# A change to a kernel

A Trainium2 kernel in raw Bass. Each change is traced through the code before it is run; then its result is given, and at the end why.

## The reference

~~~python
import numpy as np
import jax
import jax.numpy as jnp
def _softmax(x, axis=-1):
    return jax.nn.softmax(x, axis=axis)
def _gelu(x):
    return jax.nn.gelu(x, approximate=True)
def _silu(x):
    return jax.nn.silu(x)
def _sigmoid(x):
    return jax.nn.sigmoid(x)
def _layernorm(x, axis=-1, eps=1e-05):
    m = jnp.mean(x, axis=axis, keepdims=True)
    v = jnp.var(x, axis=axis, keepdims=True)
    return (x - m) / jnp.sqrt(v + eps)
def _scatter_add(tgt, idx, src, axis=0):
    return tgt.at[idx].add(src)
def _segment_sum(src, seg, n):
    return jax.ops.segment_sum(src, seg, n)
kernel_name = 'mk_prb_d1_jaxref_r4_cf94fd'
def setup_inputs(seed: int=0):
    np.random.seed(seed)
    _w = jnp.asarray
    def _L0_attn_setup():
        import jax, jax.numpy as jnp
        import numpy as np
        N_HEAD = 16
        CHUNK = 128
        def _phi(x):
            return jax.nn.elu(x) + 1.0
        def _causal_linear_attn(qp, kp, v):
            B, H, T, D = qp.shape
            NC = T // CHUNK
            def to_chunks(a):
                return a.reshape(B, H, NC, CHUNK, D).transpose(2, 0, 1, 3, 4)
            qc, kc, vc = (to_chunks(qp), to_chunks(kp), to_chunks(v))
            mask = jnp.tril(jnp.ones((CHUNK, CHUNK), dtype=bool))
            def step(carry, blk):
                S, z = carry
                q_c, k_c, v_c = blk
                scores = jnp.einsum('bhcd,bhkd->bhck', q_c, k_c)
                scores = jnp.where(mask, scores, 0.0)
                num = jnp.einsum('bhck,bhke->bhce', scores, v_c) + jnp.einsum('bhcd,bhde->bhce', q_c, S)
                den = scores.sum(-1) + jnp.einsum('bhcd,bhd->bhc', q_c, z)
                S = S + jnp.einsum('bhkd,bhke->bhde', k_c, v_c)
                z = z + k_c.sum(axis=2)
                return ((S, z), (num, den))
            S0 = jnp.zeros((B, H, D, D), dtype=qp.dtype)
            z0 = jnp.zeros((B, H, D), dtype=qp.dtype)
            _, (num, den) = jax.lax.scan(step, (S0, z0), (qc, kc, vc))
            y = num / (den[..., None] + 1e-06)
            y = y.transpose(1, 2, 0, 3, 4).reshape(B, H, T, D)
            return y
        key = jax.random.key(seed)
        k1, k2, k3 = jax.random.split(key, 3)
        B, T, E = (4, 512, 256)
        x = jax.random.normal(k1, (B, T, E), dtype=jnp.float32)
        w_attn = jax.random.normal(k2, (3 * E, E), dtype=jnp.float32) * 0.02
        w_proj = jax.random.normal(k3, (E, E), dtype=jnp.float32) * 0.02
        return {'x': x, 'w_attn': w_attn, 'w_proj': w_proj}
    _L0_attn_in = _L0_attn_setup()
    def _L0_ffn_setup():
        import jax, jax.numpy as jnp
        import numpy as np
        D_MODEL = 256
        D_FF = 1024
        NUM_EXPERTS = 8
        key = jax.random.key(seed)
        ks = jax.random.split(key, 8)
        scale_in = 1.0 / np.sqrt(D_MODEL)
        scale_ff = 1.0 / np.sqrt(D_FF)
        x = jax.random.normal(ks[0], (4, 512, D_MODEL), dtype=jnp.float32)
        gate_w = jax.random.uniform(ks[1], (NUM_EXPERTS, D_MODEL), jnp.float32, -scale_in, scale_in)
        gate_b = jax.random.uniform(ks[2], (NUM_EXPERTS,), jnp.float32, -scale_in, scale_in)
        expert_bias = jnp.zeros((NUM_EXPERTS,), dtype=jnp.float32)
        w1 = jax.random.uniform(ks[3], (NUM_EXPERTS, D_MODEL, D_FF), jnp.float32, -scale_in, scale_in)
        b1 = jax.random.uniform(ks[4], (NUM_EXPERTS, D_FF), jnp.float32, -scale_in, scale_in)
        w2 = jax.random.uniform(ks[5], (NUM_EXPERTS, D_FF, D_MODEL), jnp.float32, -scale_ff, scale_ff)
        b2 = jax.random.uniform(ks[6], (NUM_EXPERTS, D_MODEL), jnp.float32, -scale_ff, scale_ff)
        return {'x': x, 'gate_w': gate_w, 'gate_b': gate_b, 'expert_bias': expert_bias, 'w1': w1, 'b1': b1, 'w2': w2, 'b2': b2}
    _L0_ffn_in = _L0_ffn_setup()
    _d = {'L0_attn_x': _L0_attn_in['x'], 'L0_attn_w_attn': _L0_attn_in['w_attn'], 'L0_attn_w_proj': _L0_attn_in['w_proj'], 'L0_ffn_gate_w': _L0_ffn_in['gate_w'], 'L0_ffn_gate_b': _L0_ffn_in['gate_b'], 'L0_ffn_expert_bias': _L0_ffn_in['expert_bias'], 'L0_ffn_w1': _L0_ffn_in['w1'], 'L0_ffn_b1': _L0_ffn_in['b1'], 'L0_ffn_w2': _L0_ffn_in['w2'], 'L0_ffn_b2': _L0_ffn_in['b2']}
    _x0 = _d['L0_attn_x']
    _d['L0_attn_x'] = jax.random.normal(jax.random.fold_in(jax.random.key(seed), 1), (4, 1024, 256), dtype=_x0.dtype)
    del _x0
    return _d
def reference(L0_attn_x, L0_attn_w_attn, L0_attn_w_proj, L0_ffn_gate_w, L0_ffn_gate_b, L0_ffn_expert_bias, L0_ffn_w1, L0_ffn_b1, L0_ffn_w2, L0_ffn_b2):
    def _L0_attn_ref(x, w_attn, w_proj):
        import jax, jax.numpy as jnp
        import numpy as np
        N_HEAD = 16
        CHUNK = 128
        def _phi(x):
            return jax.nn.elu(x) + 1.0
        def _causal_linear_attn(qp, kp, v):
            B, H, T, D = qp.shape
            NC = T // CHUNK
            def to_chunks(a):
                return a.reshape(B, H, NC, CHUNK, D).transpose(2, 0, 1, 3, 4)
            qc, kc, vc = (to_chunks(qp), to_chunks(kp), to_chunks(v))
            mask = jnp.tril(jnp.ones((CHUNK, CHUNK), dtype=bool))
            def step(carry, blk):
                S, z = carry
                q_c, k_c, v_c = blk
                scores = jnp.einsum('bhcd,bhkd->bhck', q_c, k_c)
                scores = jnp.where(mask, scores, 0.0)
                num = jnp.einsum('bhck,bhke->bhce', scores, v_c) + jnp.einsum('bhcd,bhde->bhce', q_c, S)
                den = scores.sum(-1) + jnp.einsum('bhcd,bhd->bhc', q_c, z)
                S = S + jnp.einsum('bhkd,bhke->bhde', k_c, v_c)
                z = z + k_c.sum(axis=2)
                return ((S, z), (num, den))
            S0 = jnp.zeros((B, H, D, D), dtype=qp.dtype)
            z0 = jnp.zeros((B, H, D), dtype=qp.dtype)
            _, (num, den) = jax.lax.scan(step, (S0, z0), (qc, kc, vc))
            y = num / (den[..., None] + 1e-06)
            y = y.transpose(1, 2, 0, 3, 4).reshape(B, H, T, D)
            return y
        B, T, E = x.shape
        H = N_HEAD
        D = E // H
        qkv = x @ w_attn.T
        q, k, v = jnp.split(qkv, 3, axis=2)
        def heads(a):
            return a.reshape(B, T, H, D).transpose(0, 2, 1, 3)
        y = _causal_linear_attn(_phi(heads(q)), _phi(heads(k)), heads(v))
        y = y.transpose(0, 2, 1, 3).reshape(B, T, E)
        return y @ w_proj.T
    def _L0_ffn_ref(x, gate_w, gate_b, expert_bias, w1, b1, w2, b2):
        import jax, jax.numpy as jnp
        import numpy as np
        D_MODEL = 256
        D_FF = 1024
        NUM_EXPERTS = 8
        gate_logits = jnp.einsum('bsd,ed->bse', x, gate_w) + gate_b + expert_bias
        top_idx = jnp.argmax(gate_logits, axis=-1)
        out = jnp.zeros_like(x)
        for e in range(NUM_EXPERTS):
            mask = (top_idx == e)[..., None].astype(x.dtype)
            h = jax.nn.relu(jnp.einsum('bsd,df->bsf', x, w1[e]) + b1[e])
            y = jnp.einsum('bsf,fd->bsd', h, w2[e]) + b2[e]
            out = out + mask * y
        return out
    x = L0_attn_x
    xn = _layernorm(x, axis=-1)
    x = x + _L0_attn_ref(xn, L0_attn_w_attn, L0_attn_w_proj) + _L0_ffn_ref(xn, L0_ffn_gate_w, L0_ffn_gate_b, L0_ffn_expert_bias, L0_ffn_w1, L0_ffn_b1, L0_ffn_w2, L0_ffn_b2)
    return x
_drawn_inputs = setup_inputs
def setup_inputs(seed=0):
    import zlib
    import numpy as np
    out = dict(_drawn_inputs(seed))
    spreads = {'L0_ffn_expert_bias': (0.0, 0.1)}
    factors = {'L0_attn_w_attn': 6.716, 'L0_attn_w_proj': 6.563, 'L0_ffn_b1': 3.975, 'L0_ffn_b2': 3.165}
    for name, (base, spread) in spreads.items():
        noise = np.random.default_rng([zlib.crc32(name.encode()), seed]).standard_normal(out[name].shape)
        drawn = base * np.exp(spread * noise) if base else spread * noise
        out[name] = jnp.asarray(drawn.astype(out[name].dtype))
    for name, factor in factors.items():
        out[name] = (out[name] * factor).astype(out[name].dtype)
    return out
~~~

## The kernel

This version passes the check below. Parts that the changes do not touch are left out, as marked.

~~~python
from contextlib import ExitStack
import concourse.bass as bass
from concourse import mybir
F32 = mybir.dt.float32
F16 = mybir.dt.float16
BF16 = mybir.dt.bfloat16
I32 = mybir.dt.int32
ALU = mybir.AluOpType
ACT = mybir.ActivationFunctionType
X_AX = mybir.AxisListType.X
B, T, D = 4, 1024, 256
NT = B * T
NC = NT // 128
CPB = T // 128
H = 16
E = 8
F = 1024
NS = NT // 128 + E - 1
XSH = 10
R = 8
LAG = 12
NR = 8
NRT = 20
# ... lines 24 to 30 stand in the diff
    def up(self):
        self.n += 1
        return self.sem
def on(c):
    return 0 <= c < NC
def n_inter(c):
    return c - c // CPB
def n_state(c):
    return c + 1 - (c + 1) // CPB
def program(nc, x, wall, wp, gb, eb, w1, b1, w2, b2, cst, cst2, tri, out):
    ctx = ExitStack()
    with ctx:
        def sb(name, shape, dt):
            return ctx.enter_context(nc.sbuf_tensor(name, shape, dt))
        def sem(name):
            return ctx.enter_context(nc.semaphore(name))
        PS = [ctx.enter_context(nc.psum_tensor(f"ps{i}", [128, 512], F32)) for i in range(8)]
        W = sb("W", [128, E * 8192], F16)
# ... lines 49 to 54 left out
        L = sb("L", [128, NC, E], F32)
        GBE = sb("GBE", [128, 2, E], F32)
# ... lines 57 to 62 left out
        tri16 = sb("tri16", [128, 128], BF16)
        one16 = sb("one16", [128, 128], BF16)
# ... lines 65 to 82 left out
        def ar(a, n, dt=F32):
            v = AR[:, a:a + n]
            return v if dt == F32 else v.bitcast(dt)
        def cc(a, n, p=128):
            return CT[0:p, a:a + n]
        def sv(i):
            return SV[:, i:i + 1].bitcast(F32)
        QK = [ar(512 * i, 512) for i in range(2)]
        QM = [ar(2048 + 512 * i, 512).rearrange("p (g o n) -> p g o n", g=2, o=2) for i in range(2)]
        S32 = [ar(3072 + 512 * i, 512) for i in range(4)]
        KT32 = [ar(5120 + 256 * i, 256) for i in range(2)]
        YT1 = ar(5632, 512)
        Y32 = ar(6144, 256)
        YT2 = ar(6400, 256)
        XN = ar(6656, 256)
        V32 = [ar(6912 + 512 * i, 512).rearrange("p (h e) -> p h e", h=16) for i in range(2)]
        T32 = ar(7936, 512).rearrange("p (g h e) -> p g h e", g=2, h=8)
        WPF = ar(8448, 512).rearrange("p (k n) -> p k n", k=2)
        X16 = [t[:, 0:256].bitcast(F16) for t in XR]
        WF = ar(0, 1552).rearrange("p (k n) -> p k n", k=2)
        SQ = ar(1552, 1552).rearrange("p (k n) -> p k n", k=2)
        ONF = ar(3200, 128)
        ON2 = ar(1552, 128)[0:2, :]
        TRI = ar(3328, 128)
        ID32 = cc(C_ID, 128)
        PSC = [PS[i] for i in (2, 3, 4, 7)]
        PMX = PS[1][0:2, 264:392]
        PMA = PS[1][:, 392:394]
        PBX = PS[7][0:8, 0:128]
        PBA = PS[7][:, 128:136]
        PX = PS[0][:, 256:512].bitcast(F16)
# ... lines 114 to 139 stand in the diff
        wt = cc(C_WT, 8)
        NG = 4
        XG = [ar(i * 512, 512) for i in range(NG)]
        B2 = ar(2048, 2048)
        OUT = [ar(4096 + i * 256, 256) for i in range(3)]
        RB = [ar(4864 + i * 256, 256) for i in range(3)]
        es, es8, ids = (ar(6656 + i * NS, NS, I32) for i in range(3))
        XT16 = [ar(6144 + i * 256, 256, F16) for i in range(2)]
        H32 = [ST[:, i * 512:(i + 1) * 512] for i in range(2)]
        HH = [ST[:, 2048 + i * 256:2304 + i * 256].bitcast(F16) for i in range(4)]
        HL2 = [ST[:, 3072 + i * 256:3328 + i * 256].bitcast(F16) for i in range(4)]
# ... lines 151 to 154 left out
        def bc(ap, n):
            return ap.rearrange("p (c o) -> p c o", o=1).broadcast_to((128, ap.shape[1], n))
        def bm(ap, n):
            return ap.rearrange("p (o c) -> p o c", o=1).broadcast_to((128, n, ap.shape[1]))
# ... lines 159 to 163 left out
        def weights(n):
            ex, i, q = n // 8, n % 8 // 4, n % 4
            src = staged(n, 1)
            if i == 0:
                o = ex * 8192 + q * 512
                return src, W[:, o:o + 512], W[:, o + 2048:o + 2560]
# ... lines 170 to 175 stand in the diff
                tile[0:1, s:s + n], engines=(engine,), min_val=0, max_val=(E - 1) * unit,
                skip_runtime_bounds_check_because="a slot's expert is a sum of E - 1 comparisons, each 0 or 1")
            return {s + i: v[i] for i in range(n)}
        d_x = [sem(f"d_x{i}") for i in range(R)]
        d_scr = [sem(f"d_scr{i}") for i in range(R)]
        d_wall, d_wp, d_cst, d_tri, d_small, d_cst2, d_b2 = (
            sem(n) for n in ("d_wall", "d_wp", "d_cst", "d_tri", "d_small", "d_cst2", "d_b2"))
        d_wm = [sem(f"d_wm{i}") for i in range(4)]
        d_ws = [sem(f"d_ws{i}") for i in range(4)]
        d_gat = [sem(f"d_gat{i}") for i in range(NG)]
        d_sca = [sem(f"d_sca{i}") for i in range(3)]
        p_ones, p_id, p_one16, p_tri, p_v32 = (sem(n) for n in ("p_ones", "p_id", "p_one16", "p_tri", "p_v32"))
        t_bmx, v_bmd, t_bma, v_eb1 = (sem(n) for n in ("t_bmx", "v_bmd", "t_bma", "v_eb1"))
        v_sq, t_sq, v_sv, a_wa, v_wa, v_bm = (sem(n) for n in ("v_sq", "t_sq", "v_sv", "a_wa", "v_wa", "v_bm"))
        names = ("sums", "na", "nn", "nb", "xh", "xl", "xt", "xTc", "qk", "relu", "exp", "phi", "km", "sc", "pv", "ktr", "kt",
                 "vg", "vh", "lg", "in", "st", "t32", "y1", "yt1", "y", "yt2", "y2", "pr", "res")
        S = {n: sem(f"s_{n}") for n in names}
# ... lines 193 to 200 stand in the diff
        def sync(e):
            def load_x(c):
                if c >= R:
                    e.wait_ge(d_scr[c % R], 16 * (c // R))
                e.dma_start(XR[c % R][:, 256:512], xr[c * 128:(c + 1) * 128, :]).then_inc(d_x[c % R], 16)
            def load_max(n):
                if n >= 4:
                    e.wait_ge(v_wmx, n - 3)
# ... lines 209 to 218 left out
            e.dma_start(GBE[:, 0, :], gb).then_inc(d_small, 16)
            e.dma_start(GBE[:, 1, :], eb).then_inc(d_small, 16)
# ... lines 221 to 226 left out
            for c in range(4, R):
# ... lines 228 to 230 left out
            for p in range(NC + 5):
                c = p - 5
                if on(c):
                    e.wait_ge(S["res"], c + 1)
                    e.dma_start(scr[c * 128:(c + 1) * 128, :], XR[c % R][:, :]).then_inc(d_scr[c % R], 16)
# ... lines 236 to 249 stand in the diff
            e.wait_ge(v_sq, 1)
            for n0, n1, bank in ((0, 512, 3), (512, 776, 4)):
                for k in range(2):
# ... lines 253 to 265 left out
            def qk(c):
                e.wait_ge(S["xTc"], c + 1)
                if c == 0:
                    e.wait_ge(v_wa, 1)
                if c >= 1:
                    e.wait_ge(S["kt"], c)
# ... lines 272 to 279 left out
            def vg(c):
                if c >= 1:
                    e.wait_ge(S["lg"], c)
# ... lines 283 to 288 stand in the diff
                        n += 1
                        a = e.matmul(PS[1][:, 0:264], x_part(c, xl_, k), WA[:, wl, k, 512:776],
                                     start=(n == 1), stop=(n == 6))
# ... lines 292 to 297 left out
            def scores(c):
# ... lines 299 to 305 left out
                if c >= 2:
                    e.wait_ge(S["res"], c - 1)
# ... lines 308 to 312 left out
                a.then_inc(S["sc"], 1)
# ... lines 314 to 325 left out
            def pv(c):
                e.wait_ge(S["vh"], c + 1)
# ... lines 328 to 340 left out
                a.then_inc(S["pv"], 1)
            def st(c):
                if c % CPB == CPB - 1:
                    return
                e.wait_ge(S["kt"], c + 1)
                e.wait_ge(S["vh"], c + 1)
# ... lines 347 to 353 left out
            def yt1(c):
# ... lines 355 to 357 left out
                e.wait_ge(s_[0], min(c + 2, NC))
                if c >= 1:
                    e.wait_ge(S["res"], c)
# ... lines 361 to 368 left out
            def pr(c):
                e.wait_ge(S["y2"], c + 1)
                if c == 0:
                    e.wait_ge(d_wp, 16)
                for k in range(2):
# ... lines 374 to 386 stand in the diff
                ex = p // 4 - 1
                e.wait_ge(v_mx, ex + 1)
                e.wait_ge(S["vh"], min(p - 1, NC))
                e.wait_ge(S["lg"], min(p - 1, NC))
                e.transpose(PMX, MX[:, ex, :], ID32).then_inc(t_mx, 1)
            def mxa(p):
# ... lines 393 to 396 left out
                if ex == 0:
                    e.wait_ge(p_one16, 1)
                e.matmul(PMA, ON2, MMD[:, ex, :], start=True, stop=True).then_inc(t_mxa, 1)
            for p in range(NC + 5):
                if on(p - 3):
                    scores(p - 3)
                    st(p - 3)
                if on(p - 2):
                    ktr(p - 2)
# ... lines 406 to 411 stand in the diff
                if on(p - 4):
                    yt1(p - 4)
                if on(p - 3):
# ... lines 415 to 421 left out
                    vg(p - 1)
                if on(p - 4):
# ... lines 424 to 439 stand in the diff
                if s >= 1:
                    e.wait_ge(a_tx, s)
                x16 = XG[s % NG][:, 0:256].bitcast(F16)
# ... lines 443 to 480 left out
            e.wait_ge(v_es, 1)
# ... lines 482 to 493 left out
        def vector(e):
            e.wait_ge(d_wall, 16)
            e.tensor_tensor(SQ, WF, WF, ALU.mult).then_inc(v_sq, 1)
            def sums(c):
                e.wait_ge(d_x[c % R], 16 * (c // R + 1))
                if c >= 1:
                    e.wait_ge(S["na"], c)
                e.bn_stats(st6[:, :], XR[c % R][:, 256:512]).then_inc(S["sums"], 1)
# ... lines 502 to 506 left out
            def nb(c):
# ... lines 508 to 510 left out
                e.tensor_scalar(XN, XR[c % R][:, 256:512], mv[:, c % 4, 0:1],
                                rsn[:, c // 2 % 2, 0, c % 2:c % 2 + 1],
                                ALU.subtract, ALU.mult).then_inc(S["nb"], 1)
# ... lines 514 to 519 left out
            e.tensor_reduce(nv[:, 1:2], PS[4][:, 0:264], X_AX, ALU.max).then_inc(dv.up(), 1)
# ... lines 521 to 545 left out
            def exponent_b1():
# ... lines 547 to 552 left out
                e.tensor_scalar(EB[:, :].bitcast(I32), EB[:, :].bitcast(I32), float(1 << 23), None,
                                ALU.add).then_inc(dv.up(), 1)
                e.wait_ge(dv.sem, dv.n)
            def phi(c):
                e.wait_ge(S["exp"], c + 1)
                e.scalar_tensor_tensor(QK[c % 2], PS[0][:, :], 1.0, QK[c % 2], ALU.min, ALU.add).then_inc(S["phi"], 1)
            def s_mask(c, r):
                e.wait_ge(S["sc"], c + 1)
                if c >= 1:
                    e.wait_ge(S["pv"], c)
                e.tensor_tensor(S32[r].rearrange("p (b n) -> p b n", b=4),
                                PSC[r][:, :].rearrange("p (b n) -> p b n", b=4), msk, ALU.mult).then_inc(s_[r], 1)
            def t32(c):
# ... lines 566 to 568 left out
                if n_inter(c) > 0:
                    e.wait_ge(S["in"], n_inter(c))
                e.tensor_tensor(T32[:, :, :, 0:17], PS[6][:, 0:272].rearrange("p (g h e) -> p g h e", g=2, h=8),
                                mh, ALU.mult).then_inc(S["t32"], 1)
            def y(c):
                o = PS[2][:, :].rearrange("p (h e) -> p h e", h=16)
                d = DN[:, :].rearrange("p (h o) -> p h o", o=1)
                e.wait_ge(S["yt1"], c + 1)
                e.tensor_scalar(d, o[:, :, 16:17], 1e-6, None, ALU.add).then_inc(dv.up(), 1)
                e.wait_ge(dv.sem, dv.n)
                e.reciprocal(DN[:, :], DN[:, :]).then_inc(dv.up(), 1)
                e.wait_ge(dv.sem, dv.n)
                if c >= 1:
                    e.wait_ge(S["yt2"], c)
                e.tensor_tensor(Y32.rearrange("p (h e) -> p h e", h=16), o[:, :, 0:16],
                                d.broadcast_to((128, 16, 16)), ALU.mult).then_inc(S["y"], 1)
            def res(c):
                xb = XR[c % R]
                e.wait_ge(S["pr"], c + 1)
                e.tensor_tensor(xb[:, 256:512], PS[2][:, 256:512], xb[:, 256:512], ALU.add).then_inc(S["res"], 1)
            def w_max(n):
# ... lines 590 to 593 left out
                e.tensor_reduce(MX8[:, n % 8 // 4, n % 4:n % 4 + 1], staged(n, 0), X_AX, ALU.max,
                                apply_absolute_value=True).then_inc(v_wmx, 1)
                if n % 8 == 7:
                    e.wait_ge(v_wmx, n + 1)
                    e.tensor_reduce(MX[:, ex, :], MX8[:, :, :], X_AX, ALU.max).then_inc(v_mx, 1)
            def largest(p):
# ... lines 600 to 603 left out
                e.tensor_reduce(m, PMX, X_AX, ALU.max).then_inc(dv.up(), 1)
                e.wait_ge(dv.sem, dv.n)
                e.tensor_scalar(MMD[:, p // 4 - 1, :], cc(C_ID, 2, 2), m, None, ALU.mult).then_inc(v_mm, 1)
            def scale(p):
# ... lines 608 to 614 left out
                e.tensor_scalar(m.bitcast(I32), m.bitcast(I32), EXP, None, ALU.bitwise_and).then_inc(v_sc, 1)
                e.wait_ge(v_sc, 3 * ex + 2)
                e.tensor_scalar(SC[:, ex, :], m.bitcast(I32), -1.0, 268.0 * 2 ** 23,
                                ALU.mult, ALU.add).then_inc(v_sc, 1)
            def scales_ffn():
                m, u = EM[:, :, :].bitcast(I32), float(1 << 23)
                e.wait_ge(v_sc, 3 * E)
                e.tensor_scalar(m, SC[:, :, :], -1.0, 268 * u, ALU.mult, ALU.add).then_inc(dv.up(), 1)
                e.wait_ge(dv.sem, dv.n)
                e.scalar_tensor_tensor(EH[:, :], m[:, :, 0], 9 * u, EB[:, :].bitcast(I32),
                                       ALU.add, ALU.max).then_inc(dv.up(), 1)
                e.wait_ge(dv.sem, dv.n)
                e.tensor_scalar(SB[:, :], EH[:, :], -1.0, 268 * u, ALU.mult, ALU.add)
                e.scalar_tensor_tensor(TAs[:, :, 0], m[:, :, 0], 117 * u, EH[:, :], ALU.add, ALU.subtract)
                e.scalar_tensor_tensor(TAs[:, :, 1], m[:, :, 1], -155 * u, EH[:, :], ALU.add,
                                       ALU.add).then_inc(dv.up(), 1)
                e.wait_ge(dv.sem, dv.n)
                e.tensor_scalar(TAs[:, :, :], TAs[:, :, :], u, 254 * u, ALU.max, ALU.min)
# ... lines 633 to 703 stand in the diff
                    largest_b1()
                if on(p - 3):
# ... lines 706 to 711 stand in the diff
                if on(p - 3):
                    s_mask(p - 3, 2)
                    s_mask(p - 3, 3)
                    t32(p - 3)
                if on(p) and p > 0:
                    nb(p)
# ... lines 718 to 742 stand in the diff
            e.wait_ge(t_ids, 1)
            pid = PS[1][:, 0:NS]
            e.tensor_scalar(IDZ, pid, 0.0, 2048.0, ALU.is_equal, ALU.mult).then_inc(dv.up(), 1)
            e.wait_ge(dv.sem, dv.n)
            e.scalar_tensor_tensor(IDP, pid, 0.0, IDZ, ALU.is_gt, ALU.subtract).then_inc(dv.up(), 1)
            e.wait_ge(dv.sem, dv.n)
            e.scalar_tensor_tensor(ids[:, :], pid, 2048.0, IDP, ALU.add, ALU.subtract).then_inc(v_ids, 1)
            e.tensor_copy(es[:, :], ESF)
            e.tensor_scalar(es8[:, :], ESF, 8192.0, None, ALU.mult).then_inc(v_es, 1)
# ... lines 752 to 756 left out
            def bias(s, q):
# ... lines 758 to 764 left out
                e.scalar_tensor_tensor(H32[h % 2].rearrange("p (f n) -> p f n", f=4),
                                       PS[h % 4][:, :].rearrange("p (f n) -> p f n", f=4),
                                       TAs[:, :, 0][:, bass.ds(at[s], 1)].bitcast(F32), b,
                                       ALU.mult, ALU.add).then_inc(v_h, 1)
            def low(h):
# ... lines 770 to 775 left out
                e.scalar_tensor_tensor(HL2[h % 4], H32[h % 2], 0.0, HH[h % 4], ALU.max, ALU.subtract).then_inc(v_hl, 1)
            def rest(s):
                if s == 0:
                    e.wait_ge(d_b2, 16)
                e.wait_ge(d_gat[s % NG], 16 * (s // NG + 1))
                if s >= 3:
                    e.wait_ge(v_out, s - 2)
                e.tensor_tensor(RB[s % 3], XG[s % NG][:, 256:512], B2[:, bass.ds(at[s] * 256, 256)],
                                ALU.add).then_inc(v_rb, 1)
            def add_up(s):
# ... lines 786 to 790 left out
                e.scalar_tensor_tensor(OUT[s % 3], PS[4 + s % 2][:, 0:256], ta, RB[s % 3],
                                       ALU.mult, ALU.add).then_inc(dv.up(), 1)
                e.wait_ge(dv.sem, dv.n)
                e.scalar_tensor_tensor(OUT[s % 3], PS[4 + s % 2][:, 256:512], ta, OUT[s % 3],
                                       ALU.mult, ALU.add).then_inc(v_out, 1)
            for s in range(NS + 2):
                if s < NS:
                    if s == 0:
                        e.wait_ge(v_es, 1)
# ... lines 800 to 808 left out
        def scalar(e):
            e.wait_ge(v_sv, 1)
            e.activation(WA[:, 0, :, :], WF, ACT.Copy, scale=sv(0)).then_inc(a_wa, 1)
            def xh(c):
                e.wait_ge(S["nb"], c + 1)
                e.activation(X16[c % R][:, 0:256], XN, ACT.Copy).then_inc(S["xh"], 1)
# ... lines 815 to 819 left out
            def relu(c):
                e.wait_ge(S["qk"], c + 1)
                if c >= 2:
                    e.wait_ge(S["sc"], c - 1)
                if n_inter(c - 2) > 0:
                    e.wait_ge(S["in"], n_inter(c - 2))
# ... lines 826 to 829 left out
            def kt(c):
                e.wait_ge(S["ktr"], c + 1)
                e.wait_ge(S["xt"], min(c + 2, NC))
                if n_state(c - 2) > 0:
                    e.wait_ge(S["st"], n_state(c - 2))
                e.activation(KT32[c % 2], PS[0][:, 0:256], ACT.Copy).then_inc(S["kt"], 1)
            def vh(c):
# ... lines 837 to 839 left out
                if c >= 2:
                    e.wait_ge(S["pv"], c - 1)
                e.activation(V32[c % 2][:, :, 0:16], PS[1][:, 0:256].rearrange("p (h e) -> p h e", h=16), ACT.Copy,
                             scale=sv(1)).then_inc(S["vh"], 1)
            def lg(c):
                e.activation(L[:, c, :], PS[1][:, 256:264], ACT.Copy, scale=sv(1)).then_inc(S["lg"], 1)
            def y1(c):
                e.wait_ge(S["pv"], c + 1)
# ... lines 848 to 855 left out
            def w_hi(n):
                if not 0 <= n < NW:
                    return
                src, hi_, _ = weights(n)
                e.wait_ge(a_wsc, n + 1)
                e.activation(hi_, src, ACT.Copy).then_inc(a_whi, 1)
            def w_scale(n):
                if not 0 <= n < NW:
                    return
                src = staged(n, 1)
                e.wait_ge(v_sc, 3 * (n // 8 + 1))
                e.wait_ge(d_ws[n % 4], 16 * (n // 4 + 1))
                e.activation(src, src, ACT.Copy,
                             scale=SC[:, n // 8, n % 8 // 4:n % 8 // 4 + 1].bitcast(F32)).then_inc(a_wsc, 1)
            for p in range(NC + 5):
                if on(p - 4):
                    y1(p - 4)
# ... lines 873 to 886 stand in the diff
                    xh(p)
                if on(p - 1):
# ... lines 889 to 909 left out
        def gpsimd(e):
            e.memset(ONF, 1.0).then_inc(p_ones, 1)
            e.wait_ge(d_cst, 16)
            e.tensor_copy(id16[:, :], cc(C_ID, 128)).then_inc(p_id, 1)
            def nn(c):
# ... lines 915 to 918 left out
                e.tensor_scalar(r_[:, 1], mv[:, c % 4 - 1:c % 4 + 1, 1], 1e-5, None, ALU.add).then_inc(po.up(), 1)
                e.wait_ge(po.sem, po.n)
                e.tensor_scalar(r_[:, 0].bitcast(I32), r_[:, 1].bitcast(I32), -0.5, float(0x5f3759df),
                                ALU.mult, ALU.add).then_inc(po.up(), 1)
                e.wait_ge(po.sem, po.n)
                for k in range(3):
                    m = 1.0 if k < 2 else float(2 ** XSH)
                    e.tensor_tensor(nr[:, :], r_[:, 0], r_[:, 0], ALU.mult).then_inc(po.up(), 1)
                    e.wait_ge(po.sem, po.n)
                    e.tensor_tensor(nr[:, :], nr[:, :], r_[:, 1], ALU.mult).then_inc(po.up(), 1)
                    e.wait_ge(po.sem, po.n)
                    e.tensor_scalar(nr[:, :], nr[:, :], -0.5 * m, 1.5 * m, ALU.mult, ALU.add).then_inc(po.up(), 1)
# ... lines 931 to 936 left out
            def xl(c):
                e.wait_ge(S["xh"], c + 1)
                x16 = X16[c % R]
                e.tensor_tensor(x16[:, 256:512], XN, x16[:, 0:256], ALU.subtract).then_inc(S["xl"], 1)
            def km(c):
                e.wait_ge(S["phi"], c + 1)
                if c >= 2:
                    e.wait_ge(S["sc"], c - 1)
# ... lines 945 to 948 left out
            def w_lo(n):
                if not 0 <= n < NW:
                    return
                src, hi, lo_ = weights(n)
                e.wait_ge(a_whi, n + 1)
                e.tensor_tensor(lo_, src, hi, ALU.subtract).then_inc(p_wlo, 1)
            for p in range(NC + 5):
                if on(p) and p % 2 == 0:
                    nn(p + 1)
                if p == 1:
# ... lines 959 to 962 left out
                    e.memset(one16[:, :], 1.0)
                    e.wait_ge(t_sq, 1)
                    e.memset(ON2, 1.0).then_inc(p_one16, 1)
                    e.wait_ge(d_tri, 16)
# ... lines 967 to 984 stand in the diff
                e.indirect_dma_start(XG[s % NG], None, scr, bass.IndirectOffsetOnAxis(ids[:, s:s + 1], 0),
                                     bounds_check=NT - 1, oob_is_err=False).then_inc(d_gat[s % NG], 16)
# ... lines 987 to 990 left out
            for s in range(NG):
                gather(s)
            for s in range(NS):
                if s + NG < NS:
                    gather(s + NG)
# ... lines 996 to 998 left out
            for i in range(3):
                e.wait_ge(d_sca[i], 16 * ((NS - 1 - i) // 3 + 1))
# ... lines 1001 to 1006 left out
def kernel(**inputs):
# ... lines 1008 to 1023 left out
    b2 = np.ascontiguousarray(np.broadcast_to(np.asarray(inputs[p + "b2"]).reshape(1, E * D), (128, E * D)))
    i = np.arange(128)
    cst = np.zeros((128, C_N), np.float32)
    cst[:, C_ID:C_ID + 128] = np.eye(128)
    cst[:, C_MASK:C_MASK + 128] = i[None, :] >= i[:, None]
    cst[:, C_ME:C_ME + 2] = (i[:, None] // 16 % 2) == np.arange(2)[None]
    cst[:, C_MH:C_MH + 8] = (i[:, None] // 16) == np.arange(8)[None]
    cst[:, C_ONE:C_ONE + 8] = 1.0
    cst[:, C_WT:C_WT + 8] = 8 - np.arange(8)[None]
    cst[:, C_SL:C_SL + NS] = np.arange(NS)[None]
    cst2 = np.zeros((128, D_N), np.float32)
# ... lines 1035 to 1041 stand in the diff
    arrays, args = {}, []
    for name, a in (("x", x), ("wall", wall), ("wp", wp), ("gb", gb), ("eb", eb), ("w1", w1), ("b1", b1),
                    ("w2", w2), ("b2", b2), ("cst", cst), ("cst2", cst2), ("tri", tri)):
# ... lines 1045 to 1050 left out
~~~

## The check

Each version is built for the chip and then run in the instruction-level simulator with its race detector on. The run must end, and the outputs must be finite and agree with the reference within bounds. A version can fail by a data race, a semaphore race, a deadlock, NaN or inf, wrong values, a read of memory that it has not written, or a refusal by the build. The simulator fills memory that was never written with NaN and refuses most reads of bytes that still belong to an earlier tile. The race detector takes semaphore waits and drains, with what follows from them, as order. Queue order serves between TensorE's matmuls and transposes, except in the row-tile case below; on another engine it does not order a compute instruction's write after an earlier compute instruction's read, whatever the distance. It also counts as data races, when nothing orders them, two engines on one PSUM bank and 32-partition quadrant, reads included; two matmuls from different row tiles of one tiling mode into one bank and quadrant; and two Pool instructions in which different Q7 cores both read or both write the same 16 partitions, the cores being counted from each operand's start partition. A wait on an engine's compute instruction covers its earlier compute instructions. Most reads of SBUF or PSUM bytes last written under another tensor's name are refused, padding included.

## Change 1, to the kernel above

~~~diff
--- before.py
+++ after.py
@@ -24,7 +24,8 @@
 NW = 8 * E
 EXP = 255 << 23
 C_ID, C_MASK, C_ME, C_MH, C_ONE, C_WT, C_SL, C_T, C_N = (0, 128, 256, 258, 266, 274, 282, 321, 322)
-D_RST, D_P, D_ID, D_N = (0, 264, 392, 424)
+D_RST, D_P, D_ID, D_N = (0, 72, 200, 232)
+RND = float(3 << 22)
 class Count:
     def __init__(self, sem):
         self.sem, self.n = sem, 0
@@ -114,26 +115,23 @@
         msk = cc(C_MASK, 128).rearrange("p (o n) -> p o n", o=1).broadcast_to((128, 4, 128))
         mh = cc(C_MH, 8).rearrange("p (o h z) -> p o h z", o=1, z=1).broadcast_to((128, 2, 8, 17))
         VA = ST[:, 0:2048]
-        R1 = VA[:, 0:256].rearrange("p (c e) -> p c e", e=E)
-        R2 = VA[:, 256:512].rearrange("p (c e) -> p c e", e=E)
-        O32 = VA[:, 512:768].rearrange("p (c e) -> p c e", e=E)
-        TT = VA[:, 768:1032].rearrange("p (e c) -> p e c", e=E)
-        PI = VA[:, 1032:1296].rearrange("p (e c) -> p e c", e=E)
-        M1 = VA[:, 1296:1328]
-        M2 = VA[:, 1328:1360]
-        SLI = VA[:, 1360:1392].bitcast(I32)
-        PLI = VA[:, 1392:1424].bitcast(I32)
-        POSI = VA[:, 1424:1456].bitcast(I32)
-        NSI = VA[:, 1456:1464].bitcast(I32)
-        NSF = VA[:, 1464:1472]
-        CSF = VA[:, 1472:1480]
-        BAS = VA[:, 1480:1488]
-        O16 = VA[:, 1488:1616].bitcast(BF16)
-        O16C = O16.rearrange("p (c e) -> p c e", e=E)
-        LC = VA[:, 1624:2048]
+        RT = ar(1024, 1024)
+        LC = RT[:, 0:D_N]
+        TT = RT[:, 232:304]
+        TTC = TT.rearrange("p (e c) -> p e c", e=E)
+        OX = RT[:, 304:340].bitcast(BF16)
+        OXC = OX.rearrange("p (e c) -> p e c", e=E)
+        OA = RT[:, 340:468].bitcast(BF16).rearrange("p (c e) -> p c e", e=E)
+        R1, R2 = (RT[:, o:o + 64].rearrange("p (c e) -> p c e", e=E) for o in (468, 532))
+        M1 = RT[:, 596:604]
+        RO, KS, PL, OB = (RT[:, 604 + 32 * i:636 + 32 * i] for i in range(4))
+        NSF, CSF, BAS, NX = (RT[:, 732 + 8 * i:740 + 8 * i] for i in range(4))
+        IOH = RT[:, 764:828].bitcast(F16)
+        GBS = RT[:, 828:836]
         EQS = VA[:, 0:624].bitcast(F16).rearrange("p (c s) -> p c s", c=32)
+        RB8 = VA[:, 624:880].rearrange("p (c e) -> p c e", e=E)
+        PRK = PS[1][:, 400:472].rearrange("p (e c) -> p e c", e=E)
         WAF = WA[:, :, :, :].rearrange("p l k n -> p (l k n)")
-        BO = WAF[:, 0:1248].rearrange("p (c s) -> p c s", c=32)
         GE = WAF[:, 1248:1248 + 14 * NS].bitcast(F32).rearrange("p (s e) -> p s e", e=7)
         ESF, IDZ, IDP = (WAF[:, o:o + 2 * NS].bitcast(F32) for o in (1800, 1880, 1960))
         AO = [t[:, :].bitcast(F16).rearrange("p (c n) -> p c n", c=8) for t in XR[0:4]]
@@ -170,6 +168,13 @@
             o = ex * 8192 + 4096 + q * 1024
             w = W[:, o:o + 1024].rearrange("p (f l n) -> p f l n", f=2, l=2)
             return src.rearrange("p (f n) -> p f n", f=2), w[:, :, 0], w[:, :, 1]
+        def eights(p, first):
+            g = (p - first) // 8
+            return g if (p - first) % 8 == 0 and 0 <= g < NC // 8 else None
+        def new_quarters(p):
+            if p < NC:
+                return range(max(2 * (p - 5), 0), max(2 * (p - 4), 0))
+            return range(min(2 * (NC - 5) + 3 * (p - NC), NW), min(2 * (NC - 5) + 3 * (p - NC) + 3, NW))
         def experts(engine, tile, unit, s, n):
             n = min(n, NS - s)
             _, v = nc.values_load_multi_w_load_instructions(
@@ -193,8 +198,8 @@
         s_ = [sem(f"s_s{i}") for i in range(4)]
         v_wmx, a_wsc, a_whi, p_wlo = (sem(n) for n in ("v_wmx", "a_wsc", "a_whi", "p_wlo"))
         v_mx, t_mx, v_mm, t_mxa, v_sc, v_ffn = (sem(n) for n in ("v_mx", "t_mx", "v_mm", "t_mxa", "v_sc", "v_ffn"))
-        v_o16, t_cnt, v_es, v_bo, v_ao, t_ids, v_ids, p_xg0 = (
-            sem(n) for n in ("v_o16", "t_cnt", "v_es", "v_bo", "v_ao", "t_ids", "v_ids", "p_xg0"))
+        v_o16, v_ox, t_rk, v_own, v_es, v_eq, v_ao, t_ids, v_ids, p_xg0 = (
+            sem(n) for n in ("v_o16", "v_ox", "t_rk", "v_own", "v_es", "v_eq", "v_ao", "t_ids", "v_ids", "p_xg0"))
         v_rb, t_tx, a_tx, v_out, t_g2 = (sem(f"f_{n}") for n in ("rb", "ptx", "tx", "out", "g2"))
         t_g1, v_h, a_hh, v_hl, t_hd = (sem(f"f_{n}") for n in ("g1", "h", "hh", "hl", "hd"))
         dv, po = Count(sem("dv")), Count(sem("po"))
@@ -236,14 +241,14 @@
                 for n in (2 * p + 2, 2 * p + 3):
                     if 4 <= n < NW:
                         load_max(n)
-                for n in (2 * p - 8, 2 * p - 7):
-                    if 4 <= n < NW:
+                if p == 2:
+                    e.wait_ge(v_wa, 1)
+                    e.dma_start(LC, cst2).then_inc(d_cst2, 16)
+                for n in new_quarters(p + 1):
+                    if n >= 4:
                         load_split(n)
                 if on(c) and c + R < NC:
                     load_x(c + R)
-                if p == NC:
-                    e.wait_ge(v_wmx, NW)
-                    e.dma_start(LC, cst2).then_inc(d_cst2, 16)
             e.dma_start(B2, b2).then_inc(d_b2, 16)
         def tensor(e):
             e.wait_ge(p_ones, 1)
@@ -283,6 +288,8 @@
                     e.wait_ge(S["vh"], c)
                 if (c + 1) // 4 >= 1:
                     e.wait_ge(v_sc, 3 * ((c + 1) // 4))
+                if eights(c + 1, 11) is not None:
+                    e.wait_ge(v_own, eights(c + 1, 11) + 1)
                 n = 0
                 for k in range(2):
                     for xl_, wl in ((0, 0), (0, 1), (1, 0)):
@@ -374,13 +381,17 @@
                     a = e.matmul(PS[2][:, 256:512], YT2[:, k * 128:(k + 1) * 128], WPF[:, k, :],
                                  start=(k == 0), stop=(k == 1))
                 a.then_inc(S["pr"], 1)
-            def counts():
-                e.wait_ge(S["kt"], NC)
-                e.wait_ge(p_tri, 1)
-                e.wait_ge(v_o16, 2)
-                e.matmul(PS[0][:, 0:256], tri16[:, :], O16, start=True, stop=True)
-                e.wait_ge(p_one16, 1)
-                e.matmul(PS[0][:, 256:512], one16[:, :], O16, start=True, stop=True).then_inc(t_cnt, 1)
+            def place(g):
+                e.wait_ge(v_ox, g + 1)
+                if g == 0:
+                    e.wait_ge(p_tri, 1)
+                    e.wait_ge(p_one16, 1)
+                n = min(8 * g + 10, NC)
+                e.wait_ge(S["vh"], n)
+                e.wait_ge(S["lg"], n)
+                e.matmul(PRK, one16[:, :], OXC, start=True, stop=False)
+                e.matmul(PRK[:, :, 0:8], tri16[:, :], OA[:, 8 * g:8 * g + 8, :].rearrange("p c e -> p e c"),
+                         start=False, stop=True).then_inc(t_rk, 1)
             def mx(p):
                 if p % 4 or not 1 <= p // 4 <= E:
                     return
@@ -406,6 +417,11 @@
                 if on(p - 1):
                     xt(p - 1)
                 mx(p)
+                g = eights(p, 11)
+                if g is not None and g < 3:
+                    place(g)
+                if p == NC + 2:
+                    place(3)
                 if p == 2:
                     e.wait_ge(v_bmd, 1)
                     e.matmul(PBA, ONF[0:8, :], BMD[:, 0:8], start=True, stop=True).then_inc(t_bma, 1)
@@ -424,16 +440,14 @@
                     pr(p - 4)
                 if on(p - 3):
                     pv(p - 3)
-                if p == NC + 2:
-                    counts()
                 if p == 1:
                     e.wait_ge(v_bm, 1)
                     e.transpose(PBX, BM[:, :], ID32).then_inc(t_bmx, 1)
-            e.wait_ge(v_bo, 1)
+            e.wait_ge(v_eq, 1)
             for c in range(NC):
                 if c % 8 == 0:
                     e.wait_ge(v_ao, c // 8 + 1)
-                a = e.matmul(PS[1][:, 0:NS], AO[c // 8][:, c % 8, :], BO[:, c, :], start=(c == 0), stop=(c == NC - 1))
+                a = e.matmul(PS[1][:, 0:NS], AO[c // 8][:, c % 8, :], EQS[:, c, :], start=(c == 0), stop=(c == NC - 1))
             a.then_inc(t_ids, 1)
             def tx(s):
                 e.wait_ge(d_gat[s % NG], 16 * (s // NG + 1))
@@ -633,71 +647,78 @@
                 e.tensor_tensor(B1S[:, :].rearrange("p (x f) -> p x f", x=E), B1[:, :, :],
                                 SB[:, :].bitcast(F32).rearrange("p (x o) -> p x o", o=1).broadcast_to((128, E, 8)),
                                 ALU.mult).then_inc(v_ffn, 1)
-            def pick(c0, c1):
-                n = c1 - c0
-                w = wt.rearrange("p (o e) -> p o e", o=1).broadcast_to((128, n, E))
-                r1, r2, o32, m1, m2 = R1[:, c0:c1, :], R2[:, c0:c1, :], O32[:, c0:c1, :], M1[:, c0:c1], M2[:, c0:c1]
-                if c0 == 0:
-                    e.memset(TT[:, :, 0:1], 0.0)
+            def pick(g):
+                c0, c1 = 8 * g, 8 * g + 8
+                w = wt.rearrange("p (o e) -> p o e", o=1).broadcast_to((128, 8, E))
+                if g == 0:
+                    e.wait_ge(d_cst2, 16)
+                    e.tensor_tensor(GBS, GBE[:, 0, :], GBE[:, 1, :], ALU.add)
+                    e.tensor_copy(IOH, LC[:, D_P:D_P + 128])
+                    e.memset(TTC[:, :, 0:1], 0.0).then_inc(dv.up(), 1)
+                    e.wait_ge(dv.sem, dv.n)
                 e.wait_ge(S["lg"], c1)
-                e.tensor_tensor(r2, L[:, c0:c1, :], bm(GBE[:, 0, :], n), ALU.add).then_inc(dv.up(), 1)
-                e.wait_ge(dv.sem, dv.n)
-                e.tensor_tensor(r1, r2, bm(GBE[:, 1, :], n), ALU.add).then_inc(dv.up(), 1)
-                e.wait_ge(dv.sem, dv.n)
-                e.tensor_reduce(m1, r1, X_AX, ALU.max).then_inc(dv.up(), 1)
-                e.wait_ge(dv.sem, dv.n)
-                e.tensor_tensor(r2, r1, bc(m1, E), ALU.is_equal).then_inc(dv.up(), 1)
-                e.wait_ge(dv.sem, dv.n)
-                e.tensor_tensor(r2, r2, w, ALU.mult).then_inc(dv.up(), 1)
-                e.wait_ge(dv.sem, dv.n)
-                e.tensor_reduce(m2, r2, X_AX, ALU.max).then_inc(dv.up(), 1)
-                e.wait_ge(dv.sem, dv.n)
-                e.tensor_tensor(o32, bc(m2, E), w, ALU.is_equal).then_inc(dv.up(), 1)
-                e.wait_ge(dv.sem, dv.n)
-                e.tensor_copy(O16C[:, c0:c1, :], o32).then_inc(v_o16, 1)
+                e.tensor_tensor(R1, L[:, c0:c1, :], bm(GBS, 8), ALU.add).then_inc(dv.up(), 1)
+                e.wait_ge(dv.sem, dv.n)
+                e.tensor_reduce(M1, R1, X_AX, ALU.max).then_inc(dv.up(), 1)
+                e.wait_ge(dv.sem, dv.n)
+                e.tensor_tensor(R1, R1, bc(M1, E), ALU.is_equal).then_inc(dv.up(), 1)
+                e.wait_ge(dv.sem, dv.n)
+                e.tensor_tensor(R1, R1, w, ALU.mult).then_inc(dv.up(), 1)
+                e.wait_ge(dv.sem, dv.n)
+                e.tensor_reduce(M1, R1, X_AX, ALU.max).then_inc(dv.up(), 1)
+                e.wait_ge(dv.sem, dv.n)
+                e.tensor_tensor(OA[:, c0:c1, :], bc(M1, E), w, ALU.is_equal).then_inc(v_o16, 1)
+            def ahead(g):
+                e.wait_ge(v_o16, g + 1)
+                e.tensor_copy(TTC[:, :, 1:9], OA[:, 8 * g:8 * g + 8, :].rearrange("p c e -> p e c")).then_inc(dv.up(), 1)
+                e.wait_ge(dv.sem, dv.n)
+                if g >= 1:
+                    e.wait_ge(t_rk, g)
+                e.tensor_tensor_scan(OX, LC[:, D_RST:D_RST + 72], TT, 0.0, ALU.mult, ALU.add).then_inc(v_ox, 1)
+                if g < 3:
+                    e.wait_ge(v_ox, g + 1)
+                    e.tensor_copy(TTC[:, :, 0:1], OXC[:, :, 8:9]).then_inc(dv.up(), 1)
+                    e.wait_ge(dv.sem, dv.n)
             def bases():
-                e.wait_ge(t_cnt, 1)
-                e.tensor_copy(TT[:, :, 1:NC + 1],
-                              PS[0][:, 256:512].rearrange("p (c e) -> p e c", e=E)).then_inc(dv.up(), 1)
-                e.wait_ge(dv.sem, dv.n)
-                e.wait_ge(d_cst2, 16)
-                e.tensor_tensor_scan(VA[:, 1032:1296], LC[:, D_RST:D_RST + 264], VA[:, 768:1032], 0.0,
-                                     ALU.mult, ALU.add).then_inc(dv.up(), 1)
-                e.wait_ge(dv.sem, dv.n)
-                e.tensor_scalar(NSI, PI[:, :, NC], 127.0, None, ALU.add).then_inc(dv.up(), 1)
-                e.wait_ge(dv.sem, dv.n)
-                e.tensor_scalar(NSI, NSI, 7, None, ALU.logical_shift_right).then_inc(dv.up(), 1)
-                e.wait_ge(dv.sem, dv.n)
-                e.tensor_copy(NSF, NSI).then_inc(dv.up(), 1)
+                e.wait_ge(t_rk, 4)
+                e.tensor_scalar(NX, PRK[:, :, 8], 63.5, 1.0 / 128, ALU.add, ALU.mult).then_inc(dv.up(), 1)
+                e.wait_ge(dv.sem, dv.n)
+                e.tensor_scalar(NSF, NX, RND, RND, ALU.add, ALU.subtract).then_inc(dv.up(), 1)
                 e.wait_ge(dv.sem, dv.n)
                 e.tensor_tensor_scan(CSF, cc(C_ONE, 8), NSF, 0.0, ALU.mult, ALU.add).then_inc(dv.up(), 1)
                 e.wait_ge(dv.sem, dv.n)
                 e.tensor_tensor(BAS, CSF, NSF, ALU.subtract).then_inc(dv.up(), 1)
                 e.wait_ge(dv.sem, dv.n)
-                e.tensor_scalar(BAS, BAS, 128.0, None, ALU.mult).then_inc(dv.up(), 1)
-                e.wait_ge(dv.sem, dv.n)
-            def ranks():
-                e.tensor_tensor(PI[:, :, 0:NC], PI[:, :, 0:NC], bc(BAS, NC), ALU.add).then_inc(dv.up(), 1)
-                e.wait_ge(dv.sem, dv.n)
-                e.tensor_tensor(R1, PS[0][:, 0:256].rearrange("p (c e) -> p c e", e=E),
-                                PI[:, :, 0:NC].rearrange("p e c -> p c e"), ALU.add).then_inc(dv.up(), 1)
-                e.wait_ge(dv.sem, dv.n)
-                e.tensor_tensor(R1, R1, O32, ALU.mult).then_inc(dv.up(), 1)
-                e.wait_ge(dv.sem, dv.n)
-                e.tensor_reduce(M1, R1, X_AX, ALU.add).then_inc(dv.up(), 1)
-                e.wait_ge(dv.sem, dv.n)
-                e.tensor_copy(POSI, M1).then_inc(dv.up(), 1)
-                e.wait_ge(dv.sem, dv.n)
-                e.tensor_scalar(SLI, POSI, 7, None, ALU.logical_shift_right).then_inc(dv.up(), 1)
-                e.tensor_scalar(PLI, POSI, 127, None, ALU.bitwise_and).then_inc(dv.up(), 1)
-                e.wait_ge(dv.sem, dv.n - 1)
-                e.tensor_copy(M1, SLI).then_inc(dv.up(), 1)
-                e.wait_ge(dv.sem, dv.n - 1)
-                e.tensor_copy(M2, PLI).then_inc(dv.up(), 1)
-                e.wait_ge(dv.sem, dv.n - 1)
-                e.tensor_tensor(EQS, bm(cc(C_SL, NS), NC), bc(M1, NS), ALU.is_equal).then_inc(dv.up(), 1)
-                e.wait_ge(dv.sem, dv.n)
-            for p in range(NC + 5):
+            def own(g):
+                ro, ks, pl, ob = (t[:, 8 * g:8 * g + 8] for t in (RO, KS, PL, OB))
+                e.wait_ge(t_rk, g + 1)
+                e.tensor_tensor(R2, PRK[:, :, 0:8].rearrange("p e c -> p c e"), OA[:, 8 * g:8 * g + 8, :],
+                                ALU.mult).then_inc(v_own, 1)
+                e.wait_ge(v_own, g + 1)
+                e.tensor_reduce(ro, R2, X_AX, ALU.add).then_inc(dv.up(), 1)
+                e.wait_ge(dv.sem, dv.n)
+                e.tensor_scalar(ob, ro, -63.5, 1.0 / 128, ALU.add, ALU.mult).then_inc(dv.up(), 1)
+                e.wait_ge(dv.sem, dv.n)
+                e.tensor_scalar(ks, ob, RND, RND, ALU.add, ALU.subtract).then_inc(dv.up(), 1)
+                e.wait_ge(dv.sem, dv.n)
+                e.scalar_tensor_tensor(pl, ks, -128.0, ro, ALU.mult, ALU.add).then_inc(dv.up(), 1)
+            def tokens(g):
+                e.wait_ge(d_scr[g], 16 * (NC // R))
+                e.wait_ge(dv.sem, dv.n)
+                for c in range(8 * g, 8 * g + 8):
+                    a = e.tensor_scalar(AO[g][:, c % 8, :], IOH, PL[:, c:c + 1], LC[:, D_ID + c:D_ID + c + 1],
+                                        ALU.is_equal, ALU.mult)
+                a.then_inc(v_ao, 1)
+            def to_slots():
+                e.wait_ge(v_wmx, NW)
+                e.tensor_tensor(RB8, OA, bm(BAS, NC), ALU.mult).then_inc(dv.up(), 1)
+                e.wait_ge(dv.sem, dv.n)
+                e.tensor_reduce(OB, RB8, X_AX, ALU.add).then_inc(dv.up(), 1)
+                e.wait_ge(dv.sem, dv.n)
+                e.tensor_tensor(KS, KS, OB, ALU.add).then_inc(dv.up(), 1)
+                e.wait_ge(dv.sem, dv.n)
+                e.tensor_tensor(EQS, bm(cc(C_SL, NS), NC), bc(KS, NS), ALU.is_equal).then_inc(v_eq, 1)
+            for p in range(NC + 4):
                 if on(p - 2):
                     phi(p - 2)
                 if p == 2:
@@ -706,6 +727,8 @@
                     s_mask(p - 3, 0)
                     s_mask(p - 3, 1)
                 largest(p)
+                if eights(p, 11) is not None and eights(p, 11) < 3:
+                    own(eights(p, 11))
                 if on(p - 4):
                     y(p - 4)
                 scale(p)
@@ -718,25 +741,30 @@
                 w_max(2 * p)
                 if p == 2:
                     exponent_b1()
+                if p == NC + 2:
+                    bases()
                 if on(p - 4):
                     res(p - 4)
                 if on(p + 2):
                     sums(p + 2)
                     na(p + 2)
                 w_max(2 * p + 1)
+                if eights(p, 9) is not None and eights(p, 9) < 3:
+                    pick(eights(p, 9))
+                if eights(p, 10) is not None and eights(p, 10) < 3:
+                    ahead(eights(p, 10))
                 if p == NC:
-                    pick(0, NC - 1)
+                    for g in range(3):
+                        tokens(g)
                 if p == NC + 1:
-                    pick(NC - 1, NC)
+                    pick(3)
+                    ahead(3)
                 if p == NC + 2:
-                    bases()
-                if p == NC + 3:
-                    ranks()
-            e.tensor_tensor(BO, EQS, bc(LC[:, D_ID:D_ID + 32], NS), ALU.mult).then_inc(v_bo, 1)
-            for g in range(4):
-                e.wait_ge(d_scr[g], 16 * (NC // R))
-                e.tensor_tensor(AO[g], bm(LC[:, D_P:D_P + 128], 8), bc(M2[:, 8 * g:8 * g + 8], 128),
-                                ALU.is_equal).then_inc(v_ao, 1)
+                    own(3)
+            y(NC - 1)
+            to_slots()
+            res(NC - 1)
+            tokens(3)
             e.tensor_tensor(GE, bc(cc(C_SL, NS), 7), bm(CSF[:, 0:7], NS), ALU.is_ge).then_inc(dv.up(), 1)
             e.wait_ge(dv.sem, dv.n)
             e.tensor_reduce(ESF, GE, X_AX, ALU.add).then_inc(dv.up(), 1)
@@ -873,14 +901,18 @@
                 if on(p - 2):
                     vh(p - 2)
                     lg(p - 2)
-                w_scale(2 * (p - 5))
+                q = list(new_quarters(p))
+                for n in q[:1]:
+                    w_scale(n)
                 if on(p - 2):
                     kt(p - 2)
                 if on(p - 1):
                     xTc(p - 1)
-                w_hi(2 * (p - 5))
-                w_scale(2 * (p - 5) + 1)
-                w_hi(2 * (p - 5) + 1)
+                for n in q[:1]:
+                    w_hi(n)
+                for n in q[1:]:
+                    w_scale(n)
+                    w_hi(n)
                 if on(p - 4):
                     y2(p - 4)
                 if on(p):
@@ -967,18 +999,27 @@
                     e.tensor_copy(tri16[:, :], TRI).then_inc(p_tri, 1)
                 if on(p - 2):
                     km(p - 2)
-                w_lo(2 * (p - 5))
+                q = list(new_quarters(p))
+                for n in q[:1]:
+                    w_lo(n)
                 if on(p):
                     xl(p)
-                w_lo(2 * (p - 5) + 1)
-            e.wait_ge(S["pv"], NC)
-            for i in range(NG):
+                for n in q[1:]:
+                    w_lo(n)
+            e.wait_ge(S["in"], n_inter(NC - 1))
+            e.wait_ge(S["sc"], NC)
+            for i in range(2):
                 e.memset(XG[i], 0.0).then_inc(p_xg0, 1)
-            e.wait_ge(p_xg0, NG)
+            e.wait_ge(p_xg0, 2)
             for c in range(NC - R, NC):
                 e.wait_ge(d_scr[c % R], 16 * (c // R + 1))
             e.wait_ge(v_ids, 1)
             def gather(s):
+                if s == 2:
+                    e.wait_ge(v_es, 1)
+                    for i in range(2, NG):
+                        e.memset(XG[i], 0.0).then_inc(p_xg0, 1)
+                    e.wait_ge(p_xg0, NG)
                 if s >= NG:
                     e.wait_ge(v_rb, s - NG + 1)
                     e.wait_ge(t_tx, s - NG + 1)
@@ -1035,7 +1076,7 @@
     cst2[:, D_P:D_P + 128] = i[None]
     t = np.arange(32)[None] * 128 + i[:, None]
     cst2[:, D_ID:D_ID + 32] = np.where(t < 2048, t - 2048, t - 2047)
-    cst2[:, D_RST:D_RST + 264] = (np.arange(264) % 33 != 0)[None]
+    cst2[:, D_RST:D_RST + 72] = (np.arange(72) % 9 != 0)[None]
     tri = (i[:, None] < i[None, :]).astype(np.float32)
     cst[:, C_T] = i
     nc = _bacc.Bacc("TRN2", target_bir_lowering=False, num_devices=1)
~~~

### Trace

1. Hunks in order.
- Constants: `cst2` shrinks to 232 columns (reset 72, positions 128, ids 32). `RND` = 3·2^22 is new.
- Views: routing scratch moves from `VA` (in `ST`) to `RT = ar(1024, 1024)`. `PRK` is new on bank 1, columns 400:472. `BO` goes.
- Helpers: `eights` and `new_quarters`.
- Semaphores: `v_ox`, `t_rk`, `v_own`, `v_eq` in; `t_cnt`, `v_bo` out.
- sync: `LC` loads at p = 2 behind `v_wa`; split loads are renumbered.
- tensor: `vg` gains a `v_own` wait; `place(g)` replaces `counts`; the id matmul reads `EQS`.
- vector: `pick`, `ahead`, `own`, `tokens`, `bases`, `to_slots`, spread over p.
- scalar and gpsimd: staging follows `new_quarters`; `XG` memsets are split.
- Host: reset pattern of period 9.

2. `LC` load. `LC` is AR 1024:1256, inside `WF` (AR 0:1552). Could the DMA overwrite `WF` under a reader? It follows `e.wait_ge(v_wa, 1)`; the producer of `v_wa` is in left-out lines, though its name and the neighbouring `a_wa` fit the last use of `WF`. `pick(0)` waits `d_cst2` 16 before reading it. No fault shows.

3. Staging counts. `new_quarters(5)` is range(0, 0), `new_quarters(6)` is range(2, 4) by max(2, 0), max(4, 0). p = 5 gives range(max(0,0), max(2,0)) = 0..1, so the first figure here was wrong: quarters 0, 1 come at p = 5 and 2, 3 at p = 6. At p = 31 the quarters are 52, 53. Then p = 32 gives 54–56, 33 gives 57–59, 34 gives 60–62, 35 gives 63, 36 none. All 64 appear once, in order, and scalar and gpsimd use the same function.

4. Does `place` deadlock with `vg`? `eights(p, 11)` is 0 at p = 11. Tensor `place(0)` waits `v_ox` 1 (vector `ahead(0)`, p = 10) and `vh`, `lg` at 10 (scalar at p = 11, fed by `vg(9)` at p = 10). Later in p = 11, `vg(10)` has c + 1 = 11 and waits `v_own` 1, which vector `own(0)` gives at p = 11 after `t_rk` 1. Groups 1 and 2 repeat at 19 and 27. `place(3)` comes at p = 34, after `ahead(3)` at p = 33. No cycle is seen.

5. Bank 1 conflicts. `PRK` lies beside `vg`'s 0:264, `PMX` 264:392 and `PMA` 392:394. Before `place(0)` the scalar reads through `vh`/`lg` 10 have ended. The next write, `vg(10)`, waits for the vector's PSUM read, since `v_own` is on that very `tensor_tensor`; the next scalar read of the bank follows `vg(10)`. `start=True` clears bits only, and earlier groups there are closed. The order holds.

6. Numbers. `OX` in BF16 carries per-partition counts up to 32, exact. (count + 63.5)/128 rounded by `RND` gives the ceiling: 128 gives 1.496 → 1, 129 gives 1.504 → 2, 0 gives 0.496 → 0. Rank: (127 − 63.5)/128 → 0, (128 − 63.5)/128 = 0.504 → 1. These agree with the old shifts.

7. Who else owns AR 1024:2048 while routing runs? `QK` ends at 1024 and `QM` begins at 2048. `SQ` (1552:3104) was consumed early. But `ON2 = ar(1552, 128)[0:2, :]` is AR 1552:1680, partitions 0 and 1, i.e. `RT` offsets 528:656. Against it:
- `R1`, offset 468:532, is AR 1492:1556: overlaps four columns.
- `R2`, 532:596, is AR 1556:1620: wholly inside.
- `M1`, 596:604, is AR 1620:1628: inside.
- `RO`, 604:636, is AR 1628:1660: inside.
- `KS`, 636:668, is AR 1660:1692: overlaps twenty columns.

8. Is `ON2` dead by then? It is set once: `e.memset(ON2, 1.0).then_inc(p_one16, 1)` in gpsimd at p = 1. It is read by `e.matmul(PMA, ON2, MMD[:, ex, :], start=True, stop=True)` once per expert. `mx` runs for `1 <= p // 4 <= E`, p = 4, 8, ..., 32. `pick(0)` writes `R1` and `M1` at p = 9, and `own(0)` writes `R2`, `RO`, `KS` at p = 11. Experts 2 to 7 (p = 12 onward) still read `ON2`, and nothing sets it again in the printed code. The writes span all 128 partitions, so partitions 0 and 1 are hit.

9. Is the clash a race first? `vg` at p = 8 has c + 1 = 8 and waits `v_sc` 6, so expert 1's scale, which consumes `PMA`, precedes vector's p = 9 work. The next `ON2` read uses `MMD` for ex = 2, published by `v_mm` on a vector instruction after `own(0)`; a wait on it covers the earlier vector writes. Later groups (p = 17–19, 25–27) fall between p = 16, 20, 24, 28 the same way. So the reads are ordered and simply find the wrong bytes. All names are views of one tensor `AR`, so no name refusal follows.

10. What does the matmul give? It computes lhsT.T @ rhs, so output row m is `ON2[0, m]`·max0 and `ON2[1, m]`·max1. Rows 4 to 67 take `R2`, which is rank times a one-hot: at least seven of every eight entries are 0. `PMA` is then 0 there instead of the expert maximum. The exponent mask leaves 0, and `SC` = 268·2^23 exceeds int32, whose largest value is about 256·2^23. Saturated, the bits 0x7fffffff read as NaN. The lines reading `PMA` are left out and might clamp small values. In that case `SC` becomes an enormous power of two: normally the scaled maximum is about 2^14, already near the top of F16, so `w_hi` would store inf and `w_lo` would subtract it. If conversion wrapped instead, weights would become nearly zero: finite but wrong.

11. Spread: `w_scale` applies this `SC` to experts 2–7, and every FFN matmul contracts over the partitions, so a bad row reaches every output of those experts.

12. Remaining places, briefly. `AO` in `XR[0:4]` follows `d_scr[g]` at 64. Only `XG[0:2]` are cleared early; `XG[2]`, `XG[3]` lie over `RT`, and their memsets wait for `v_es`, after the vector's last use of `LC` and `CSF`. `EQS`, `RB8` in `ST` wait `v_wmx` 64. None fails sooner.

13. Weighing: the overwritten `ON2` is certain on every schedule, with no wait able to mend it. Non-finite scales or F16 weights are the likely first sign; finite wrong values are the alternative if the conversion wraps. The forecast is failure by NaN or inf.

Verdict before the run: it produces NaN or inf (chance of passing: 3 in 100).

### Result

The version produced NaN or inf.

~~~text
NonfiniteError: W has 35840 nonfinite elements, 54.6875%
~~~

## Trying a fix

Steps 7 to 11 found it: zeroed `ON2` rows spoil `SC`, hence `W`. If 54.6875% is of [128, 512], 35840 means 70 rows. RT offsets 836:1024 are free; `ON2` moves there. Separately, vector's `range(NC + 4)` already runs `y(31)` and `res(31)` before their explicit calls.

~~~diff
--- before.py
+++ after.py
@@ -104,5 +104,5 @@
         SQ = ar(1552, 1552).rearrange("p (k n) -> p k n", k=2)
         ONF = ar(3200, 128)
-        ON2 = ar(1552, 128)[0:2, :]
+        ON2 = ar(1860, 128)[0:2, :]
         TRI = ar(3328, 128)
         ID32 = cc(C_ID, 128)
@@ -719,5 +719,5 @@
                 e.wait_ge(dv.sem, dv.n)
                 e.tensor_tensor(EQS, bm(cc(C_SL, NS), NC), bc(KS, NS), ALU.is_equal).then_inc(v_eq, 1)
-            for p in range(NC + 4):
+            for p in range(NC + 3):
                 if on(p - 2):
                     phi(p - 2)
~~~

AR 1860:1988 lies after `GBS`, ending at 1860, and before `QM` at 2048. It is inside `SQ`, so the `t_sq` wait still serves, and `XG[3]` clears it only after `v_es`. Ending the vector loop at p = 34 leaves chunk 31's `y` and `res` once each; `phi`, `s_mask` and `own(3)` have run by then. The main risk is a tail fault that the NaN hid. Chance of passing: 83 in 100.

The patched version passed the check.

The run confirms the two hunks together: the non-finite W is gone and the check passes; the patched version was not run on a chip. Neither hunk was tested alone, so the doubled-tail fault rests on the code. "zeroed `ON2` rows" should read zeroed entries: one in column m spoils one value in row m of `PMA`. The patch cures and gives up nothing: as far as the printed lines show, p = 35 did only the two calls that the tail makes again; the guards of `largest`, `scale` and `w_max` are left out. `ON2` could also start anywhere from 1860 to 1920.

## Why change 1 failed

A constant set once must keep its bytes until its last read. Before the change the routing scratch lay in `VA`, inside `ST`, apart from `ON2`. The code decides the case: live bytes are reused, and since the overwrite is ordered, a chip would be harmed too.

The second rule: a trip copied out as a tail must leave the loop, unless it is safe to run twice. The second `res(31)` would add the projection to `XR[7]` again, with no wait for the store of chunk 31, which the first `res(31)` released. The second `y(31)` would rewrite `Y32` only after its last reader, because the first `res(31)` waited for `pr` 32, which follows chunk 31's `yt2`.

The trace in hindsight. The forecast was right. Step 8 decided it. Step 3's "`new_quarters(5)` is range(0, 0)" is false, and the trace corrected it there: range(0, 2). Step 10 rested on left-out lines of `scale`. The result rules out its finite, wrapped branch as the first sign.

The trace missed the doubled `y(NC - 1)` and `res(NC - 1)`: at p = 35, `on(p - 4)` is true for 31. The patched version does not have it.

To carry over. When scratch moves to another range of a shared arena, compare its offsets with every view of that arena, including small constants set once, and check each one's last read. When a loop's last trip is copied out as a tail, check that the loop no longer runs it.
